# A change to a kernel

A Trainium2 kernel in raw Bass. Each change is traced through the code before it is run; then its result is given, and at the end why.

## The kernel

This version passes the check below. Parts that the changes do not touch are left out, as marked.

~~~python
from contextlib import ExitStack
import concourse.bass as bass
from concourse import mybir
F32 = mybir.dt.float32
BF16 = mybir.dt.bfloat16
I32 = mybir.dt.int32
ALU = mybir.AluOpType
ACT = mybir.ActivationFunctionType
# ... lines 9 to 15 stand in the diff
    DH = 64
    H = INNER // DH
    E, F, _ = W2.shape
    assert W1b1.shape == (E, P, F + F // P)
    T = B * S // P
    NPAIR = T // 2
    PAIRS_PER_BATCH = S // P // 2
    HC = INNER // P
    HPC = P // DH
    FC = F // P
    HL = H * L
    HALF = HL // 2
    NCH = -(-HL // P)
    LASTC = HL - (NCH - 1) * P
    BL = B * L
    SCALE = float(DH) ** -0.5
    NTOK = B * S
    REGION = NTOK
    NJ = T + E - 1
    ROW = D + 4
    MEAN, RSTD, GATE, TOKEN = D, D + 1, D + 2, D + 3
    NW = 4
    DROP = float(2 * NTOK)
    assert D == P and H % 2 == 0 and LASTC < P and 4 * P == 512
    x_rows = x.rearrange("b s d -> (b s) d")
    out_rows = out.rearrange("b s d -> (b s) d")
    x_tiles = x_rows.rearrange("(t p) d -> p t d", p=P)
    scratch = nc.dram_tensor("expert_rows", [E * REGION, ROW], F32, kind="Internal").ap()
    with ExitStack() as es:
        def sb(name, shape, dt=F32):
            return es.enter_context(nc.sbuf_tensor(name, shape, dt))
        def sem(name):
# ... lines 48 to 58 stand in the diff
        wr_sb = sb("wr_sb", [P, E])
        w2_sb = sb("w2_sb", [P, E * FC * D])
        b2_bc = sb("b2_bc", [P, E * D])
        gates = sb("gates", [P, 2])
        tg = sb("tg", [P, 2])
        bo_row = sb("bo_row", [1, D])
        bo4 = sb("bo4", [1, B, D])
        ident = sb("ident", [P, P])
# ... lines 67 to 78 stand in the diff
        mv1 = sb("mv1", [P, T, 2])
        rstd1 = sb("rstd1", [P, T])
        xn = sb("xn", [P, 2, D])
# ... lines 82 to 87 left out
        rows = sb("rows", [P, T, ROW])
# ... lines 89 to 95 stand in the diff
        xn2T = sb("xn2T", [P, 2, P])
# ... lines 97 to 107 left out
        place_f = sb("place_f", [P, 2])
        place_i = sb("place_i", [P, 2], I32)
        payload = sb("payload", [P, 2, ROW])
        cnt = sb("cnt", [P, E])
# ... lines 112 to 128 stand in the diff
        drop = sb("drop", [P, NJ])
        erows = sb("erows", [P, NJ, ROW])
        exn = sb("exn", [P, 2, D])
# ... lines 132 to 138 left out
        bank = es.enter_context(nc.psum_tensor("bank", [P, 8, 512], F32))
        PT0, PT1, ATT, MISC = 4, 5, 6, 7
# ... lines 141 to 147 stand in the diff
            return [sem(f"{name}{s}") for s in range(2)]
        def semk(name):
            return [sem(f"{name}{k}") for k in range(NW)]
        memsets, consts, setup_ready, setup_act, setup_dve, tanh_ready, bo4_ready = sems(
            "memsets", "consts", "setup_ready", "setup_act", "setup_dve", "tanh_ready", "bo4_ready")
        stats1_ready, mv1_ready, var1_ready, rstd1_ready = sems("stats1_ready", "mv1_ready", "var1_ready", "rstd1_ready")
        xn_ready, xT_ready, xnT_ready = sems("xn_ready", "xT_ready", "xnT_ready")
        scores_ready, max_ready, exp_ready = sem2("scores_ready"), sem2("max_ready"), sem2("exp_ready")
        rsum_ready, probs_ready = sem2("rsum_ready"), sem2("probs_ready")
        pT_ready, probsT_ready = sem2("pT_ready"), sem2("probsT_ready")
        attn_ready, resid_ready, stats2_ready = sem2("attn_ready"), sem2("resid_ready"), sem2("stats2_ready")
        mv2_ready, var2_ready, rstd2_ready, stats_in_rows, xn2_ready, x2T_ready, xn2T_ready = sems(
            "mv2_ready", "var2_ready", "rstd2_ready", "stats_in_rows", "xn2_ready", "x2T_ready", "xn2T_ready")
# ... lines 161 to 181 stand in the diff
            who = groups[n][3]
            count = sum(1 for g in groups[:n + 1] if g[3] == who)
            eng.wait_ge(setup_act if who == "act" else setup_dve, count)
        def group(what, index):
            return next(n for n, g in enumerate(groups) if g[:2] == (what, index))
        def last_in_bank(b, before):
            return max((n for n, g in enumerate(groups[:before]) if g[2] == b), default=None)
        def empty(eng, src_bank, what, i):
            act = eng is nc.scalar
            def copy(dst, src, scale=None):
                if act:
                    return nc.scalar.activation(dst, src, ACT.Copy, scale=1.0 if scale is None else scale)
                if scale is None:
# ... lines 195 to 208 stand in the diff
        def fixed_wait(eng):
            eng.wait_ge(consts, 1)
        def one(t, lo=0, hi=D):
            return lambda tensor: tensor[:, bass.ds(t, 1), lo:hi].rearrange("p o d -> p (o d)")
        LOOP = (3, NPAIR - 2)
        def pairs(eng, pair):
            for j in range(LOOP[0]):
                pair(j)
            with eng.Fori(*LOOP) as j:
                pair(j)
            pair(NPAIR - 2)
            pair(NPAIR - 1)
        def runs(j, lag=0, ahead=0):
            return not isinstance(j, int) or (j >= lag and j + ahead < NPAIR)
        def normalise_x(dve, p, first=False):
# ... lines 224 to 229 left out
        def copy_xT(dve, p):
            dve.wait_ge(xT_ready, p + 1)
            nc.vector.tensor_copy(xnT[:, :, :].rearrange("p i k -> p (i k)"), bank[:, MISC, 0:2 * P]).then_inc(xnT_ready, 1)
        def head_max(dve, p, s):
            dve.wait_ge(scores_ready[s], p + 1)
            nc.vector.tensor_reduce(negmax[:, s, :].rearrange("p (b h) -> p b h", b=2),
                                    bank[:, 2 * s:2 * s + 2, 0:HALF].rearrange("p b (h l) -> p b h l", l=L),
                                    AX, ALU.max, negate=True).then_inc(max_ready[s], 1)
        def invert_sums(dve, p, s):
            dve.wait_ge(exp_ready[s], p + 1)
            nc.vector.reciprocal(rsum[:, s, :], expsum[:, s, :]).then_inc(rsum_ready[s], 1)
# ... lines 241 to 260 left out
        def copy_x2T(dve, r):
            dve.wait_ge(x2T_ready, r + 1)
            nc.vector.tensor_copy(xn2T[:, :, :].rearrange("p i k -> p (i k)"), bank[:, MISC, 0:2 * P]).then_inc(xn2T_ready, 1)
# ... lines 264 to 267 left out
        def copy_logits(dve, r):
            dve.wait_ge(logits_ready, r + 1)
            nc.vector.tensor_copy(logits[:, :, :].rearrange("p i e -> p (i e)"), bank[:, MISC, 0:2 * E]).then_inc(logits_copied, 1)
        def max_logit(dve, r):
            dve.wait_ge(logits_copied, r + 1)
            nc.vector.tensor_reduce(neg_lmax[:, :], logits[:, :, :], AX, ALU.max, negate=True).then_inc(neg_lmax_ready, 1)
        def subtract_max(dve, r):
            dve.wait_ge(neg_lmax_ready, r + 1)
            if not (isinstance(r, int) and r < 1):
                dve.wait_ge(lexp_ready, r)
            nc.vector.tensor_tensor(below_max[:, :, :], logits[:, :, :], by_token(neg_lmax[:, :]), ALU.add).then_inc(below_ready, 1)
        def mark_maxima(dve, r):
            dve.wait_ge(below_ready, r + 1)
            nc.vector.scalar_tensor_tensor(is_max[:, :, :], below_max[:, :, :], 0.0, by_expert(rev[:, :]),
                                           ALU.is_equal, ALU.mult).then_inc(marks_ready, 1)
        def first_maximum(dve, r):
            dve.wait_ge(marks_ready, r + 1)
            nc.vector.tensor_reduce(first_max[:, :], is_max[:, :, :], AX, ALU.max).then_inc(first_ready, 1)
        def mark_expert(dve, r):
            dve.wait_ge(first_ready, r + 1)
            nc.vector.tensor_tensor(onehot[:, :, :], by_expert(rev[:, :]), by_token(first_max[:, :]), ALU.is_equal)\
                .then_inc(onehot_ready, 1)
        def count_tokens(dve, r, i):
            dve.wait_ge(running_ready[0], r + 1) if i else dve.wait_ge(onehot_ready, r + 1)
            nc.vector.tensor_tensor(one(2 * r + i + 1, 0, E)(running), one(2 * r + i, 0, E)(running),
                                    onehot[:, i, :], ALU.add).then_inc(running_ready[i], 1)
        def place_row(dve, r):
# ... lines 295 to 300 left out
            nc.vector.tensor_tensor(place[:, :, :], place[:, :, :], onehot[:, :, :], ALU.mult).then_inc(own_ready, 1)
            dve.wait_ge(lsum_ready, r + 1)
            nc.vector.reciprocal(lrec[:, :], lsum[:, :]).then_inc(lrec_ready, 1)
            dve.wait_ge(own_ready, r + 1)
            nc.vector.reduce_sum(place_f[:, :], place[:, :, :], AX).then_inc(sum_ready, 1)
# ... lines 306 to 320 stand in the diff
            with eng.Fori(1, (NJ - 4) // NW) as q:
                for k in range(1, NW + 1):
                    slot(NW * q + k, k % NW, q + k // NW)
            for j in range((NJ - 4) // NW * NW + 1, NJ):
                slot(j, j % NW, j // NW)
        block = es.enter_context(nc.Block())
# ... lines 327 to 342 stand in the diff
            sp.dma_start(w2_sb[:, :].rearrange("p (e c d) -> p e c d", e=E, c=FC),
                         W2.rearrange("e (c p) d -> p e c d", p=P)).then_inc(w2_in, 16)
            def load_tile(j, k):
                _, (row, w1_row) = nc.values_load_multi_w_load_instructions(
                    where_i[0:1, bass.ds(j, 1), :].rearrange("p o w -> p (o w)"), engines=[sp.engine],
                    min_val=0, max_val=E * REGION - P,
                    skip_runtime_bounds_check_because="the plan keeps every tile inside its expert's region")
                w1_row = nc.s_assert_within(w1_row, 0, (E - 1) * P, skip_runtime_bounds_check_because="an expert number times 128")
                sp.dma_start(erows[:, bass.ds(j, 1), :].rearrange("p o w -> p (o w)"),
# ... lines 352 to 360 stand in the diff
                for k in range(NW):
                    sp.wait_ge(hbias_ready[k], q)
                    load_tile(NW * q + k, k)
            for j in range(NJ // NW * NW, NJ):
                sp.wait_ge(hbias_ready[j % NW], j // NW)
# ... lines 366 to 378 stand in the diff
                                    base=0, pattern=[[1, P]], channel_multiplier=-1).then_inc(consts, 1)
            def count_up(dst, step, n, base=0, per_partition=0):
# ... lines 381 to 390 stand in the diff
            nc.gpsimd.memset(running[:, 0, :], 0.0).then_inc(consts, 1)
# ... lines 392 to 396 left out
            def normalise(p, s):
                pool.wait_ge(rsum_ready[s], p + 1)
                v = probs[:, s, 0:HL].rearrange("p (h l) -> p h l", h=H)
                nc.gpsimd.tensor_tensor(v, v, rsum[:, s, :].unsqueeze(2).to_broadcast([P, H, L]), ALU.mult)\
                    .then_inc(probs_ready[s], 1)
            def invert_std(r):
                pool.wait_ge(mv2_ready, r + 1)
                nc.gpsimd.tensor_tensor(var2[:, :].unsqueeze(2), mv2[:, :, 1:2], eps[:, :].unsqueeze(2), ALU.add)\
                    .then_inc(var2_ready, 1)
# ... lines 406 to 439 stand in the diff
                pool.wait_ge(token_ready[k], uses)
                nc.gpsimd.indirect_dma_start(out_rows, bass.IndirectOffsetOnAxis(token_i[:, k:k + 1], 0),
# ... lines 442 to 451 left out
        def _(act):
            act.dma_start(wqT[:, :, :], Wq_t.rearrange("(c p) d -> p c d", p=P)).then_inc(wq_in, 16)
            act.dma_start(gates[:, 0:1], g_xattn.rearrange("(o g) -> o g", o=1).partition_broadcast(P)).then_inc(gates_in, 16)
            act.dma_start(gates[:, 1:2], g_ffn.rearrange("(o g) -> o g", o=1).partition_broadcast(P)).then_inc(gates_in, 16)
            act.dma_start(bo_row[:, :], bo.rearrange("(o d) -> o d", o=1)).then_inc(bo_in, 16)
# ... lines 457 to 466 stand in the diff
                    act.wait_ge(pT_ready[s], p)
                for h in range(H):
                    src = bank[:, 2 * s + h // (H // 2), (h % (H // 2)) * L:(h % (H // 2) + 1) * L]
                    step = nc.scalar.activation(probs[:, s, h * L:(h + 1) * L], src, ACT.Exp,
# ... lines 471 to 478 left out
            def router_exps(r):
                act.wait_ge(below_ready, r + 1)
                if not (isinstance(r, int) and r < 1):
                    act.wait_ge(lsum_ready, r)
                nc.scalar.activation(lexp[:, :, :].rearrange("p i e -> p (i e)"),
                                     below_max[:, :, :].rearrange("p i e -> p (i e)"), ACT.Exp).then_inc(lexp_ready, 1)
# ... lines 485 to 499 stand in the diff
                    pass
                else:
                    act.wait_ge(h_ready[(k - 2) % NW], uses - (k < 2))
                nc.scalar.activation(exT[:, k % 2, :], bank[:, k % 2, 0:P], ACT.Copy).then_inc(exT_ready[k], 1)
# ... lines 504 to 520 left out
        def _(pe):
            def setup(lo, hi):
                for n in range(lo, hi):
# ... lines 524 to 541 stand in the diff
                    else:
                        for k in range(B):
                            step = nc.tensor.transpose(bank[0:LASTC, b, k * P:(k + 1) * P], vwT[:, k, (NCH - 1) * P:HL], ident[:, :])
                    step.then_inc(setup_ready, 1)
            def transpose_x(p, guard=None):
# ... lines 547 to 549 left out
                for i in range(2):
                    step = nc.tensor.transpose(bank[:, MISC, i * P:(i + 1) * P], xn[:, i, :], ident[:, :])
# ... lines 552 to 586 left out
            def transpose_x2(r, guard):
                pe.wait_ge(xn2_ready, r + 1)
                pe.wait_ge(*guard)
                for i in range(2):
                    step = nc.tensor.transpose(bank[:, MISC, i * P:(i + 1) * P], xn2[:, i, :], ident[:, :])
                step.then_inc(x2T_ready, 1)
            def router(r):
                pe.wait_ge(xn2T_ready, r + 1)
                pe.wait_ge(wr_in, 16)
                for i in range(2):
                    step = nc.tensor.matmul(bank[:, MISC, i * E:(i + 1) * E], xn2T[:, i, :], wr_sb[:, :], start=True, stop=True)
                step.then_inc(logits_ready, 1)
            def ranks(r):
# ... lines 600 to 603 left out
                nc.tensor.matmul(bank[:, MISC, 0:2 * E], ones_bf[:, :],
                                 running[:, bass.ds(2 * r, 2), :].rearrange("p i e -> p (i e)"),
                                 start=False, stop=True).then_inc(rank_ready, 1)
# ... lines 607 to 632 stand in the diff
            emptied(pe, group("A", H - 2))
# ... lines 634 to 636 left out
            pe.wait_ge(xnT_ready, 2)
            setup(len(k_side), len(groups))
# ... lines 639 to 646 stand in the diff
            pe.wait_ge(rank_read, NPAIR)
            pe.wait_ge(running_ready[1], NPAIR)
            nc.tensor.matmul(bank[:, MISC, 0:E], ones_bf[:, :], running[:, T, :], start=True, stop=True).then_inc(cnt_ready, 1)
# ... lines 650 to 682 left out
                outputs(j, k, q + 1)
# ... lines 684 to 758 stand in the diff
                subtract_max(dve, r)
                mark_maxima(dve, r)
                first_maximum(dve, r)
                mark_expert(dve, r)
                count_tokens(dve, r, 0)
# ... lines 764 to 818 stand in the diff
                dve.wait_ge(erows_in[k], 16 * uses)
                if not (k < 2 and isinstance(uses, int) and uses < 2):
# ... lines 821 to 853 left out
# ... lines 854 to 862 stand in the diff
    import numpy as _np
# ... lines 864 to 866 left out
# ... lines 867 to 873 stand in the diff
    arrays, args = {}, []
    for name in _INS:
# ... lines 876 to 885 left out
~~~

## The check

Each version is built for the chip and then run in the instruction-level simulator with its race detector on. The run must end, and the outputs must be finite and agree with the reference within bounds. A version can fail by a data race, a semaphore race, a deadlock, NaN or inf, wrong values, a read of memory that it has not written, or a refusal by the build. The simulator fills memory that was never written with NaN and refuses most reads of bytes that still belong to an earlier tile. The race detector takes semaphore waits and drains, with what follows from them, as order. Queue order serves between TensorE's matmuls and transposes, except in the row-tile case below; on another engine it does not order a compute instruction's write after an earlier compute instruction's read, whatever the distance. It also counts as data races, when nothing orders them, two engines on one PSUM bank and 32-partition quadrant, reads included; two matmuls from different row tiles of one tiling mode into one bank and quadrant; and two Pool instructions in which different Q7 cores both read or both write the same 16 partitions, the cores being counted from each operand's start partition. A wait on an engine's compute instruction covers its earlier compute instructions. Most reads of SBUF or PSUM bytes last written under another tensor's name are refused, padding included.

## Change 1, to the kernel above

~~~diff
--- before.py
+++ after.py
@@ -9,7 +9,7 @@
 AX = mybir.AxisListType.X
 P = 128
 EPS = 1e-5
-def flamingo_block(nc, x, ctx_t, g_xattn, g_ffn, Wq_t, Wk, Wv, Wo, bo, Wr, W1b1, W2, b2, out):
+def flamingo_block(nc, x, ctx_t, g_xattn, g_ffn, Wq_t, Wk_t, Wv_t, Wo, bo, Wr, W1b1, W2, b2, out):
     B, S, D = x.shape
     C, _, L = ctx_t.shape
     INNER = Wq_t.shape[0]
@@ -48,11 +48,11 @@
             return es.enter_context(nc.semaphore(name))
         ctxT = sb("ctxT", [C, BL])
         wqT = sb("wqT", [P, HC, P])
-        wk_sb = sb("wk_sb", [C, INNER])
-        wv_sb = sb("wv_sb", [C, INNER])
+        wkT = sb("wkT", [P, HC, C])
+        wvT = sb("wvT", [P, HC, C])
         wo_sb = sb("wo_sb", [P, HC, D])
-        kT = sb("kT", [P, HC, BL])
-        vT = sb("vT", [P, HC, BL])
+        qk = sb("qk", [C, H, D])
+        vo = sb("vo", [C, H, D])
         A = sb("A", [P, B * HL])
         vwT = sb("vwT", [P, B, HL])
         vw = sb("vw", [P, B, NCH, D])
@@ -67,12 +67,13 @@
         tri = sb("tri", [P, P], BF16)
         ones_bf = sb("ones_bf", [P, P], BF16)
         rev = sb("rev", [P, E])
-        expert_no = sb("expert_no", [P, E])
         region_no = sb("region_no", [P, E])
         ones8 = sb("ones8", [P, E])
         tile_edge = sb("tile_edge", [P, T])
         tile_no = sb("tile_no", [P, NJ])
+        tile_row = sb("tile_row", [P, NJ])
         part_no = sb("part_no", [P, 1])
+        gelu_warm = sb("gelu_warm", [P, 1])
         pad = sb("pad", [P, ROW])
         x_sb = sb("x_sb", [P, T, D])
         stats1 = sb("stats1", [P, T, 6])
@@ -89,7 +90,6 @@
         stats2 = sb("stats2", [P, 2, 6])
         mv2 = sb("mv2", [P, 2, 2])
         var2 = sb("var2", [P, 2])
-        rstd2 = sb("rstd2", [P, 2])
         xn2 = sb("xn2", [P, 2, D])
         eps = sb("eps", [P, 2])
         minus_half = sb("minus_half", [P, T])
@@ -112,17 +112,18 @@
         above = sb("above", [P, E, T])
         ntiles = sb("ntiles", [P, E])
         cum_in = sb("cum_in", [P, E])
-        cum_ex = sb("cum_ex", [P, E])
-        sel = sb("sel", [P, NJ, E])
-        sel2 = sb("sel2", [P, NJ, E])
-        picked = sb("picked", [P, 3, NJ, E])
+        deltas = sb("deltas", [P, 3, E - 1])
+        passed = sb("passed", [P, NJ, E - 1])
+        picked = sb("picked", [P, 3, NJ, E - 1])
         pick = sb("pick", [P, 3, NJ])
         wanted = sb("wanted", [P, NJ])
+        first_free = sb("first_free", [P, 1])
         last_start = sb("last_start", [P, NJ])
         start = sb("start", [P, NJ])
         low = sb("low", [P, NJ])
         high = sb("high", [P, NJ])
-        row_f = sb("row_f", [P, NJ])
+        not_below = sb("not_below", [P, NJ])
+        own = sb("own", [P, NJ])
         where_i = sb("where_i", [P, NJ, 2], I32)
         w2_at_i = sb("w2_at_i", [P, NJ], I32)
         b2_at_i = sb("b2_at_i", [P, NJ], I32)
@@ -141,7 +142,7 @@
         ctx_in, wq_in, wk_in, wv_in, wo_in = (sem(n) for n in ("ctx_in", "wq_in", "wk_in", "wv_in", "wo_in"))
         x_in = [sem(f"x_in{b}") for b in range(B)]
         gates_in, wr_in, bo_in, b2_in, w2_in = (sem(n) for n in ("gates_in", "wr_in", "bo_in", "b2_in", "w2_in"))
-        pads_out, bias_row_in = sem("pads_out"), sem("bias_row_in")
+        bias_row_in = sem("bias_row_in")
         def sems(*names):
             return [sem(n) for n in names]
         def sem2(name):
@@ -161,21 +162,22 @@
         logits_ready, logits_copied, neg_lmax_ready, below_ready, marks_ready, first_ready, onehot_ready = sems(
             "logits_ready", "logits_copied", "neg_lmax_ready", "below_ready", "marks_ready", "first_ready", "onehot_ready")
         running_ready, lexp_ready = sem2("running_ready"), sem("lexp_ready")
-        lsum_ready, lrec_ready, gate_ready, payload_ready = sems("lsum_ready", "lrec_ready", "gate_ready", "payload_ready")
-        rank_ready, rank_read, own_ready, sum_ready, place_ready = sems(
-            "rank_ready", "rank_read", "own_ready", "sum_ready", "place_ready")
-        scattered = sem2("scattered")
+        lsum_ready, lrec_ready, gate_ready = sems("lsum_ready", "lrec_ready", "gate_ready")
+        rank_ready, rank_read, own_ready, sum_ready = sems("rank_ready", "rank_read", "own_ready", "sum_ready")
+        payload_ready = sem2("payload_ready")
+        regions_written = sem2("regions_written")
         cnt_ready, plan_step = sem("cnt_ready"), sem("plan_step")
         erows_in, w1_in = semk("erows_in"), semk("w1_in")
         exn_ready, exT_psum, exT_ready = semk("exn_ready"), semk("exT_psum"), semk("exT_ready")
         h_ready, hbias_ready, hid_ready = semk("h_ready"), semk("hbias_ready"), semk("hid_ready")
         y_ready, ybias_ready, token_ready, eout_ready, stored = (
             semk("y_ready"), semk("ybias_ready"), semk("token_ready"), semk("eout_ready"), semk("stored"))
-        k_side = [("kT", c, c, ("dve", "act")[c % 2]) for c in range(HC)]
-        k_side += [("A", h, (4 + h) % 8, ("dve", "act")[h % 2]) for h in range(H)]
-        v_side = [("vT", c, 4 + c, "dve") for c in range(HC)]
-        v_side += [("vwT", h, 4 + h % 4, "dve") for h in range(H)]
-        v_side += [("vw", b, 4 + b, "dve") for b in range(B)]
+        HPB = 4
+        k_side = [("qk", i, i, ("dve", "act")[i % 2]) for i in range(H // HPB)]
+        k_side += [("A", h, (2 + h) % 8, ("dve", "act")[h % 2]) for h in range(H)]
+        v_side = [("vo", i, 4 + i, "dve") for i in range(H // HPB)]
+        v_side += [("vwT", h, 4 + (2 + h) % 4, ("dve", "act")[h % 2]) for h in range(H)]
+        v_side += [("vw", b, 4 + b, ("dve", "act")[b % 2]) for b in range(B)]
         v_side += [("vw_last", 0, 4, "dve")]
         groups = k_side + v_side
         def emptied(eng, n):
@@ -195,14 +197,14 @@
                     return nc.vector.tensor_copy(dst, src)
                 return nc.vector.tensor_scalar(dst, src, scale, None, ALU.mult)
             per_b = bank[:, src_bank, 0:BL].rearrange("p (b l) -> p b l", b=B)
-            if what == "kT":
-                return copy(kT[:, i, :], bank[:, src_bank, 0:BL], SCALE)
+            if what == "qk":
+                return copy(qk[:, i * HPB:(i + 1) * HPB, :].rearrange("c h d -> c (h d)"), bank[0:C, src_bank, :], SCALE)
             if what == "A":
                 return copy(A[:, :].rearrange("p (b h l) -> p b h l", b=B, h=H)[:, :, i, :], per_b)
-            if what == "vT":
-                return copy(vT[:, i, :], bank[:, src_bank, 0:BL])
+            if what == "vo":
+                return copy(vo[:, i * HPB:(i + 1) * HPB, :].rearrange("c h d -> c (h d)"), bank[0:C, src_bank, :], tg[0:C, 0:1])
             if what == "vwT":
-                return copy(vwT[:, :, i * L:(i + 1) * L], per_b, tg[:, 0:1])
+                return copy(vwT[:, :, i * L:(i + 1) * L], per_b)
             if what == "vw":
                 return copy(vw[:, i, 0:NCH - 1, :].rearrange("p c d -> p (c d)"), bank[:, src_bank, :])
             return copy(vw[0:LASTC, :, NCH - 1, :], bank[0:LASTC, src_bank, :].rearrange("p (b d) -> p b d", b=B))
@@ -306,15 +308,13 @@
             dve.wait_ge(lrec_ready, r + 1)
             nc.vector.tensor_scalar(rows[:, bass.ds(2 * r, 2), GATE:GATE + 1], lrec[:, :].unsqueeze(2), tg[:, 1:2], None,
                                     ALU.mult).then_inc(gate_ready, 1)
-        def send_payload(dve, r):
-            if not (isinstance(r, int) and r < 1):
-                for i in range(2):
-                    dve.wait_ge(scattered[i], 16 * r)
+        def send_payload(dve, r, i):
+            dve.wait_ge(regions_written[i], 16 * (r + E // 2))
             dve.wait_ge(sum_ready, r + 1)
-            nc.vector.tensor_copy(place_i[:, :], place_f[:, :]).then_inc(place_ready, 1)
+            nc.vector.tensor_copy(place_i[:, i:i + 1], place_f[:, i:i + 1])
             dve.wait_ge(gate_ready, r + 1)
             dve.wait_ge(stats_in_rows, r + 1)
-            nc.vector.tensor_copy(payload[:, :, :], rows[:, bass.ds(2 * r, 2), :]).then_inc(payload_ready, 1)
+            nc.vector.tensor_copy(payload[:, i, :], one(2 * r + i, 0, ROW)(rows)).then_inc(payload_ready[i], 1)
         def slots(eng, slot):
             for j in range(NW + 1):
                 slot(j, j % NW, j // NW)
@@ -327,16 +327,16 @@
         @block.sync
         def _(sp):
             per = S // P
+            sp.dma_start(wkT[:, :, :], Wk_t.rearrange("(i p) c -> p i c", p=P)).then_inc(wk_in, 16)
             sp.dma_start(ctxT[:, :], ctx_t.rearrange("c b l -> c (b l)")).then_inc(ctx_in, 16)
-            sp.dma_start(wk_sb[:, :], Wk).then_inc(wk_in, 16)
             sp.dma_start(x_sb[:, 0:per, :], x_tiles[:, 0:per, :]).then_inc(x_in[0], 16)
-            sp.dma_start(wv_sb[:, :], Wv).then_inc(wv_in, 16)
+            sp.dma_start(wvT[:, :, :], Wv_t.rearrange("(i p) c -> p i c", p=P)).then_inc(wv_in, 16)
             sp.dma_start(wo_sb[:, :, :], Wo.rearrange("(c p) d -> p c d", p=P)).then_inc(wo_in, 16)
             for b in range(1, B):
                 sp.dma_start(x_sb[:, b * per:(b + 1) * per, :], x_tiles[:, b * per:(b + 1) * per, :]).then_inc(x_in[b], 16)
             sp.wait_ge(memsets, 4)
             for e in range(E):
-                sp.dma_start(scratch[e * REGION:e * REGION + P, :], pad[:, :]).then_inc(pads_out, 16)
+                sp.dma_start(scratch[e * REGION:e * REGION + P, :], pad[:, :]).then_inc(regions_written[e % 2], 16)
             sp.wait_ge(bo4_ready, 1)
             sp.dma_start(vw[LASTC:LASTC + 1, :, NCH - 1, :], bo4[:, :, :]).then_inc(bias_row_in, 16)
             sp.dma_start(b2_bc[:, :], b2.rearrange("(o e) d -> o (e d)", o=1).partition_broadcast(P)).then_inc(b2_in, 16)
@@ -352,9 +352,9 @@
                              scratch[bass.ds(row, P), :]).then_inc(erows_in[k], 16)
                 sp.dma_start(w1_sb[:, k, :], W1b1.rearrange("e p f -> (e p) f")[bass.ds(w1_row, P), :])\
                     .then_inc(w1_in[k], 16)
-            sp.wait_ge(plan_step, PLAN_STEPS)
-            for s in range(2):
-                sp.wait_ge(scattered[s], 16 * NPAIR)
+            sp.wait_ge(plan_step, ROWS_PLANNED)
+            for i in range(2):
+                sp.wait_ge(regions_written[i], 16 * (NPAIR + E // 2))
             for j in range(NW):
                 load_tile(j, j)
             with sp.Fori(1, NJ // NW) as q:
@@ -366,13 +366,13 @@
                 load_tile(j, j % NW)
         @block.gpsimd
         def _(pool):
+            nc.gpsimd.memset(ones_bf[:, :], 1.0).then_inc(memsets, 1)
             nc.gpsimd.memset(ident[:, :], 0.0).then_inc(memsets, 1)
             nc.gpsimd.memset(tri[:, :], 1.0).then_inc(memsets, 1)
-            nc.gpsimd.memset(ones_bf[:, :], 1.0).then_inc(memsets, 1)
             nc.gpsimd.memset(pad[:, :], 0.0).then_inc(memsets, 1)
             nc.gpsimd.memset(minus_half[:, :], -0.5).then_inc(consts, 1)
             nc.gpsimd.memset(eps[:, :], EPS).then_inc(consts, 1)
-            pool.wait_ge(memsets, 2)
+            pool.wait_ge(memsets, 3)
             nc.gpsimd.affine_select(out=ident[:, :], in_=ident[:, :], compare_op=ALU.not_equal, fill=1.0,
                                     base=0, pattern=[[-1, P]], channel_multiplier=1).then_inc(consts, 1)
             nc.gpsimd.affine_select(out=tri[:, :], in_=tri[:, :], compare_op=ALU.is_gt, fill=0.0,
@@ -381,10 +381,10 @@
                 nc.gpsimd.iota(dst, [[step, n]], base=base, channel_multiplier=per_partition,
                                allow_small_or_imprecise_dtypes=True).then_inc(consts, 1)
             count_up(rev[:, :], -1, E, base=E)
-            count_up(expert_no[:, :], 1, E)
             count_up(region_no[:, :], REGION, E)
             count_up(tile_edge[:, :], P, T)
             count_up(tile_no[:, :], 1, NJ)
+            count_up(tile_row[:, :], P, NJ)
             count_up(part_no[:, :], 0, 1, per_partition=1)
             count_up(rows[:, :, TOKEN:TOKEN + 1].rearrange("p t o -> p (t o)"), P, T, per_partition=1)
             nc.gpsimd.memset(ones8[:, :], 1.0).then_inc(consts, 1)
@@ -406,34 +406,36 @@
                 pool.wait_ge(var2_ready, r + 1)
                 nc.gpsimd.tensor_tensor(mv2[:, :, 1:2], var2[:, :].unsqueeze(2), minus_half[:, 0:2].unsqueeze(2), ALU.pow)\
                     .then_inc(rstd2_ready, 1)
-            def scatter(pairs_placed):
+            def scatter(i, placed):
                 fixed_wait(pool)
-                pool.wait_ge(place_ready, pairs_placed)
-                pool.wait_ge(payload_ready, pairs_placed)
-                for i in range(2):
-                    nc.gpsimd.indirect_dma_start(scratch, bass.IndirectOffsetOnAxis(place_i[:, i:i + 1], 0),
-                                                 payload[:, i, :], None,
-                                                 bounds_check=E * REGION - 1, oob_is_err=False)\
-                        .then_inc(scattered[i], 16)
+                pool.wait_ge(payload_ready[i], placed)
+                nc.gpsimd.indirect_dma_start(scratch, bass.IndirectOffsetOnAxis(place_i[:, i:i + 1], 0),
+                                             payload[:, i, :], None,
+                                             bounds_check=E * REGION - 1, oob_is_err=False)\
+                    .then_inc(regions_written[i], 16)
             def pair(j, placed):
+                normalise(j, 0)
+                if runs(j, lag=3):
+                    scatter(0, placed)
                 normalise(j, 1)
                 if runs(j, lag=1):
                     invert_std(j - 1)
-                if runs(j, lag=2):
-                    scatter(placed)
-                if runs(j, ahead=1):
-                    normalise(j + 1, 0)
-            normalise(0, 0)
-            pool.wait_ge(pads_out, 16 * E)
+                if runs(j, lag=3):
+                    scatter(1, placed)
+            for i in range(2):
+                pool.wait_ge(regions_written[i], 16 * E // 2)
             for j in range(LOOP[0]):
-                pair(j, j - 1)
-            with pool.Fori(LOOP[0] - 1, LOOP[1] - 1) as placed:
-                pair(placed + 1, placed)
-            pair(NPAIR - 2, NPAIR - 3)
-            pair(NPAIR - 1, NPAIR - 2)
+                pair(j, j - 2)
+            with pool.Fori(LOOP[0] - 2, LOOP[1] - 2) as placed:
+                pair(placed + 2, placed)
+            pair(NPAIR - 2, NPAIR - 4)
+            pair(NPAIR - 1, NPAIR - 3)
+            scatter(0, NPAIR - 2)
+            scatter(1, NPAIR - 2)
             invert_std(NPAIR - 1)
-            scatter(NPAIR - 1)
-            scatter(NPAIR)
+            for placed in (NPAIR - 1, NPAIR):
+                for i in range(2):
+                    scatter(i, placed)
             def store(k, uses):
                 fixed_wait(pool)
                 pool.wait_ge(eout_ready[k], uses)
@@ -457,10 +459,12 @@
             act.dma_start(wr_sb[:, :], Wr).then_inc(wr_in, 16)
             act.wait_ge(gates_in, 32)
             nc.scalar.activation(tg[:, :], gates[:, :], ACT.Tanh).then_inc(tanh_ready, 1)
-            for n, (what, i, b, who) in enumerate(groups):
-                if who == "act":
-                    act.wait_ge(setup_ready, n + 1)
-                    empty(nc.scalar, b, what, i).then_inc(setup_act, 1)
+            def empty_groups(lo, hi):
+                for n in range(lo, hi):
+                    what, i, b, who = groups[n]
+                    if who == "act":
+                        act.wait_ge(setup_ready, n + 1)
+                        empty(nc.scalar, b, what, i).then_inc(setup_act, 1)
             def exps(p, s):
                 act.wait_ge(max_ready[s], p + 1)
                 if not (isinstance(p, int) and p < 1):
@@ -485,15 +489,18 @@
             def pair(j):
                 exps(j, 1)
                 copy_probsT(j, 0)
+                if runs(j, ahead=1):
+                    exps(j + 1, 0)
                 if runs(j, lag=2):
                     router_exps(j - 2)
-                if runs(j, ahead=1):
-                    exps(j + 1, 0)
                 copy_probsT(j, 1)
+            empty_groups(0, len(k_side))
             exps(0, 0)
+            empty_groups(len(k_side), len(groups))
             pairs(act, pair)
             router_exps(NPAIR - 2)
             router_exps(NPAIR - 1)
+            nc.scalar.activation(gelu_warm[:, :], ident[:, 0:1], ACT.Gelu)
             def copy_rowsT(k, uses):
                 act.wait_ge(exT_psum[k], uses)
                 if k < 2 and isinstance(uses, int) and uses < 2:
@@ -524,18 +531,21 @@
                     what, i, b, _ = groups[n]
                     if (prev := last_in_bank(b, n)) is not None:
                         emptied(pe, prev)
-                    if what in ("kT", "vT"):
-                        pe.wait_ge(wk_in if what == "kT" else wv_in, 16)
+                    if what in ("qk", "vo"):
+                        pe.wait_ge(wk_in if what == "qk" else wv_in, 16)
+                        pe.wait_ge(wq_in if what == "qk" else wo_in, 16)
+                        w, m = (wkT, wqT) if what == "qk" else (wvT, wo_sb)
+                        for h in range(HPB):
+                            c, at = (i * HPB + h) // HPC, (i * HPB + h) % HPC * DH
+                            step = nc.tensor.matmul(bank[0:C, b, h * D:(h + 1) * D], w[at:at + DH, c, :], m[at:at + DH, c, :],
+                                                    start=True, stop=True)
+                    elif what in ("A", "vwT"):
+                        emptied(pe, group("qk" if what == "A" else "vo", i // HPB))
                         pe.wait_ge(ctx_in, 16)
-                        w = wk_sb if what == "kT" else wv_sb
-                        step = nc.tensor.matmul(bank[:, b, 0:BL], w[:, i * P:(i + 1) * P], ctxT[:, :], start=True, stop=True)
-                    elif what in ("A", "vwT"):
-                        c, at = i // HPC, (i % HPC) * DH
-                        emptied(pe, group("kT" if what == "A" else "vT", c))
-                        pe.wait_ge(wq_in if what == "A" else wo_in, 16)
-                        w, m = (wqT, kT) if what == "A" else (wo_sb, vT)
-                        step = nc.tensor.matmul(bank[:, b, 0:BL], w[at:at + DH, c, :], m[at:at + DH, c, :], start=True, stop=True)
+                        w = qk if what == "A" else vo
+                        step = nc.tensor.matmul(bank[:, b, 0:BL], w[:, i, :], ctxT[:, :], start=True, stop=True)
                     elif what == "vw":
+                        emptied(pe, group("vwT", H - 2))
                         emptied(pe, group("vwT", H - 1))
                         for c in range(NCH - 1):
                             step = nc.tensor.transpose(bank[:, b, c * P:(c + 1) * P], vwT[:, i, c * P:(c + 1) * P], ident[:, :])
@@ -607,26 +617,31 @@
             def pair(j):
                 if runs(j, ahead=1):
                     scores(j + 1, 0)
+                if runs(j, lag=2):
+                    transpose_x2(j - 2, (rank_read, j - 2) if runs(j, lag=3) else (xnT_ready, j + 2))
                 transpose_probs(j, 0)
-                if runs(j, lag=2):
-                    ranks(j - 2)
                 if runs(j, lag=1):
                     attend(j - 1, 1)
+                if runs(j, lag=2):
+                    router(j - 2)
                 if runs(j, ahead=1):
                     scores(j + 1, 1)
                 if runs(j, ahead=2):
-                    transpose_x(j + 2, (rank_read, j - 1) if runs(j, lag=2) else (xnT_ready, j + 2))
+                    transpose_x(j + 2, (logits_copied, j - 1) if runs(j, lag=2) else (xnT_ready, j + 2))
                 transpose_probs(j, 1)
-                if runs(j, lag=1):
-                    transpose_x2(j - 1, (xnT_ready, j + 3) if runs(j, ahead=2) else (rank_read, j - 1))
                 attend(j, 0)
-                if runs(j, lag=1):
-                    router(j - 1)
+                if runs(j, lag=2):
+                    if runs(j, ahead=2):
+                        pe.wait_ge(xnT_ready, j + 3)
+                    ranks(j - 2)
+            pe.wait_ge(memsets, 1)
+            for _ in range(9):
+                nc.tensor.matmul(bank[:, MISC, :], ones_bf[:, :], ones_bf[:, :].unsqueeze(1).to_broadcast([P, 4, P]),
+                                 start=True, stop=True)
             pe.wait_ge(consts, CONSTS)
             setup(0, len(k_side))
-            transpose_x(0, (setup_dve if groups[last_in_bank(MISC, len(k_side))][3] == "dve" else setup_act,
-                            sum(1 for g in groups[:last_in_bank(MISC, len(k_side)) + 1]
-                                if g[3] == groups[last_in_bank(MISC, len(k_side))][3])))
+            emptied(pe, last_in_bank(MISC, len(k_side)))
+            transpose_x(0)
             for b in range(4):
                 emptied(pe, last_in_bank(b, len(k_side)))
             emptied(pe, group("A", H - 1))
@@ -639,8 +654,10 @@
             emptied(pe, last_in_bank(MISC, len(groups)))
             pairs(pe, pair)
             r = NPAIR - 1
+            transpose_x2(r - 1, (rank_read, r - 1))
+            attend(r, 1)
+            router(r - 1)
             ranks(r - 1)
-            attend(r, 1)
             transpose_x2(r, (rank_read, r))
             router(r)
             ranks(r)
@@ -684,75 +701,88 @@
             slots(pe, slot)
         @block.vector
         def _(dve):
-            for n, (lo, hi) in enumerate(((0, S // P), (S // P, T))):
-                for b in range(lo * P // S, hi * P // S):
-                    dve.wait_ge(x_in[b], 16)
-                with dve.Fori(lo, hi) as t:
-                    nc.vector.bn_stats(one(t, 0, 6)(stats1), one(t)(x_sb)).then_inc(stats1_ready, 1)
+            def statistics(t):
+                nc.vector.bn_stats(stats1[:, t, :], x_sb[:, t, :]).then_inc(stats1_ready, 1)
+            def aggregate(lo, hi):
                 for t in range(lo, hi):
                     dve.wait_ge(stats1_ready, t + 1)
                     nc.vector.bn_aggr(mv1[:, t, :], stats1[:, t, :]).then_inc(mv1_ready, 1)
                 dve.wait_ge(mv1_ready, hi)
-                nc.vector.tensor_scalar(rstd1[:, lo:hi].unsqueeze(2), mv1[:, lo:hi, 1:2], EPS, None, ALU.add).then_inc(var1_ready, 1)
-                if n == 0:
-                    empty_some = [g for g in range(len(k_side)) if groups[g][3] == "dve"]
-                    for g in empty_some:
-                        dve.wait_ge(setup_ready, g + 1)
-                        empty(nc.vector, groups[g][2], *groups[g][:2]).then_inc(setup_dve, 1)
-                        if g == empty_some[1]:
-                            dve.wait_ge(rstd1_ready, 1)
-                            normalise_x(dve, 0, True)
-                    copy_xT(dve, 0)
-                    normalise_x(dve, 1)
-                    head_max(dve, 0, 0)
-                    head_max(dve, 0, 1)
-                    copy_xT(dve, 1)
-                    dve.wait_ge(bo_in, 16)
-                    dve.wait_ge(tanh_ready, 1)
-                    nc.vector.tensor_scalar(bo4[:, :, :], bo_row[:, :].unsqueeze(1).to_broadcast([1, B, D]), tg[0:1, 0:1],
-                                            None, ALU.mult).then_inc(bo4_ready, 1)
-                    for g in range(len(k_side), len(groups)):
-                        if g == group("vwT", 0):
-                            invert_sums(dve, 0, 0)
-                        dve.wait_ge(setup_ready, g + 1)
-                        empty(nc.vector, groups[g][2], *groups[g][:2]).then_inc(setup_dve, 1)
+                nc.vector.tensor_scalar(rstd1[:, lo:hi].unsqueeze(2), mv1[:, lo:hi, 1:2], EPS, None, ALU.add)\
+                    .then_inc(var1_ready, 1)
+            def empty_group(g):
+                dve.wait_ge(setup_ready, g + 1)
+                empty(nc.vector, groups[g][2], *groups[g][:2]).then_inc(setup_dve, 1)
+            TB = S // P
+            dve.wait_ge(x_in[0], 16)
+            for t in range(TB):
+                statistics(t)
+            aggregate(0, TB)
+            k_dve = [g for g in range(len(k_side)) if groups[g][3] == "dve"]
+            assert len(k_dve) == B + 1
+            for n, g in enumerate(k_dve):
+                empty_group(g)
+                if n == 1:
+                    dve.wait_ge(rstd1_ready, 1)
+                    normalise_x(dve, 0, True)
+                if n >= 1 and n < B:
+                    dve.wait_ge(x_in[n], 16)
+                    for t in range(n * TB, (n + 1) * TB):
+                        statistics(t)
+            copy_xT(dve, 0)
+            normalise_x(dve, 1)
+            aggregate(TB, T)
+            head_max(dve, 0, 0)
+            head_max(dve, 0, 1)
+            copy_xT(dve, 1)
+            dve.wait_ge(bo_in, 16)
+            dve.wait_ge(tanh_ready, 1)
+            nc.vector.tensor_scalar(bo4[:, :, :], bo_row[:, :].unsqueeze(1).to_broadcast([1, B, D]), tg[0:1, 0:1],
+                                    None, ALU.mult).then_inc(bo4_ready, 1)
+            for g in range(len(k_side), len(groups)):
+                if g == group("vwT", 2):
+                    invert_sums(dve, 0, 0)
+                if groups[g][3] == "dve":
+                    empty_group(g)
             dve.wait_ge(rstd1_ready, 2)
             dve.wait_ge(consts, CONSTS)
             def pair(j):
-                r = j - 2
-                if runs(j, lag=2):
-                    copy_logits(dve, r)
-                    max_logit(dve, r)
-                if runs(j, ahead=2):
-                    normalise_x(dve, j + 2)
-                if runs(j, lag=2):
-                    subtract_max(dve, r)
+                if not (isinstance(j, int) and j < 1):
+                    invert_sums(dve, j, 0)
+                if runs(j, lag=1):
+                    residual(dve, j - 1, 0)
+                if runs(j, lag=3):
+                    place_row(dve, j - 3)
+                    send_payload(dve, j - 3, 0)
                 if runs(j, ahead=1):
                     head_max(dve, j + 1, 0)
                 if runs(j, lag=2):
-                    mark_maxima(dve, r)
-                    first_maximum(dve, r)
-                    mark_expert(dve, r)
-                    count_tokens(dve, r, 0)
-                    count_tokens(dve, r, 1)
+                    copy_x2T(dve, j - 2)
+                if runs(j, ahead=2):
+                    normalise_x(dve, j + 2)
                 invert_sums(dve, j, 1)
-                if runs(j, lag=2):
-                    place_row(dve, r)
+                if runs(j, lag=3):
+                    send_payload(dve, j - 3, 1)
                 if runs(j, lag=1):
                     residual(dve, j - 1, 1)
                     aggregate_x2(dve, j - 1)
                 if runs(j, lag=2):
-                    send_payload(dve, r)
+                    copy_logits(dve, j - 2)
                 if runs(j, ahead=1):
                     head_max(dve, j + 1, 1)
+                if runs(j, lag=2):
+                    max_logit(dve, j - 2)
                 if runs(j, ahead=2):
                     copy_xT(dve, j + 2)
+                if runs(j, lag=2):
+                    subtract_max(dve, j - 2)
+                    mark_maxima(dve, j - 2)
+                    first_maximum(dve, j - 2)
+                    mark_expert(dve, j - 2)
+                    count_tokens(dve, j - 2, 0)
+                    count_tokens(dve, j - 2, 1)
                 if runs(j, lag=1):
                     normalise_x2(dve, j - 1)
-                    copy_x2T(dve, j - 1)
-                if runs(j, ahead=1):
-                    invert_sums(dve, j + 1, 0)
-                residual(dve, j, 0)
             def route(r):
                 copy_logits(dve, r)
                 max_logit(dve, r)
@@ -764,55 +794,72 @@
                 count_tokens(dve, r, 1)
             pairs(dve, pair)
             r = NPAIR - 1
-            route(r - 1)
-            place_row(dve, r - 1)
-            send_payload(dve, r - 1)
+            residual(dve, r, 0)
+            place_row(dve, r - 2)
+            for i in range(2):
+                send_payload(dve, r - 2, i)
+            copy_x2T(dve, r - 1)
             residual(dve, r, 1)
             aggregate_x2(dve, r)
+            route(r - 1)
             normalise_x2(dve, r)
+            place_row(dve, r - 1)
             copy_x2T(dve, r)
+            for i in range(2):
+                send_payload(dve, r - 1, i)
             route(r)
             place_row(dve, r)
-            send_payload(dve, r)
-            done = [0]
+            for i in range(2):
+                send_payload(dve, r, i)
+            steps = [0]
             def plan(step):
                 step.then_inc(plan_step, 1)
-                done[0] += 1
-                dve.wait_ge(plan_step, done[0])
-            def over_tiles(v):
-                return v.unsqueeze(1).to_broadcast([P, NJ, E])
-            by_tile = tile_no[:, :].unsqueeze(2).to_broadcast([P, NJ, E])
+                steps[0] += 1
+            def need():
+                dve.wait_ge(plan_step, steps[0])
             dve.wait_ge(cnt_ready, 1)
+            plan(nc.vector.tensor_tensor(above[:, :, :], bank[:, MISC, 0:E].unsqueeze(2).to_broadcast([P, E, T]),
+                                         tile_edge[:, :].unsqueeze(1).to_broadcast([P, E, T]), ALU.is_gt))
             plan(nc.vector.tensor_copy(cnt[:, :], bank[:, MISC, 0:E]))
-            plan(nc.vector.tensor_tensor(above[:, :, :], cnt[:, :].unsqueeze(2).to_broadcast([P, E, T]),
-                                         tile_edge[:, :].unsqueeze(1).to_broadcast([P, E, T]), ALU.is_gt))
+            need()
             plan(nc.vector.reduce_sum(ntiles[:, :], above[:, :, :], AX))
+            plan(nc.vector.tensor_copy(deltas[:, 0, :], ones8[:, 0:E - 1]))
+            plan(nc.vector.tensor_tensor(deltas[:, 2, :], cnt[:, 1:E], cnt[:, 0:E - 1], ALU.subtract))
+            need()
             plan(nc.vector.tensor_tensor_scan(cum_in[:, :], ones8[:, :], ntiles[:, :], 0.0, ALU.mult, ALU.add))
-            plan(nc.vector.tensor_tensor(cum_ex[:, :], cum_in[:, :], ntiles[:, :], ALU.subtract))
-            plan(nc.vector.tensor_tensor(sel[:, :, :], by_tile, over_tiles(cum_ex[:, :]), ALU.is_ge))
-            plan(nc.vector.tensor_tensor(sel2[:, :, :], by_tile, over_tiles(cum_in[:, :]), ALU.is_lt))
-            plan(nc.vector.tensor_tensor(sel[:, :, :], sel[:, :, :], sel2[:, :, :], ALU.mult))
-            plan(nc.vector.tensor_tensor(picked[:, 0, :, :], sel[:, :, :], over_tiles(cum_ex[:, :]), ALU.mult))
-            plan(nc.vector.tensor_tensor(picked[:, 1, :, :], sel[:, :, :], over_tiles(cnt[:, :]), ALU.mult))
-            plan(nc.vector.tensor_tensor(picked[:, 2, :, :], sel[:, :, :], over_tiles(expert_no[:, :]), ALU.mult))
+            plan(nc.vector.tensor_scalar(deltas[:, 1, :], ntiles[:, 0:E - 1], float(P), None, ALU.mult))
+            plan(nc.vector.tensor_scalar(first_free[:, :], cnt[:, 0:1], float(-P), None, ALU.add))
+            need()
+            plan(nc.vector.tensor_tensor(passed[:, :, :], tile_no[:, :].unsqueeze(2).to_broadcast([P, NJ, E - 1]),
+                                         cum_in[:, 0:E - 1].unsqueeze(1).to_broadcast([P, NJ, E - 1]), ALU.is_ge))
+            need()
+            plan(nc.vector.tensor_tensor(picked[:, :, :, :], passed[:, :, :].unsqueeze(1).to_broadcast([P, 3, NJ, E - 1]),
+                                         deltas[:, :, :].unsqueeze(2).to_broadcast([P, 3, NJ, E - 1]), ALU.mult))
+            need()
             plan(nc.vector.reduce_sum(pick[:, :, :], picked[:, :, :, :], AX))
-            first_tile, count, expert = pick[:, 0, :], pick[:, 1, :], pick[:, 2, :]
-            plan(nc.vector.tensor_tensor(wanted[:, :], tile_no[:, :], first_tile, ALU.subtract))
-            plan(nc.vector.tensor_scalar(wanted[:, :], wanted[:, :], float(P), None, ALU.mult))
-            plan(nc.vector.tensor_scalar(last_start[:, :], count, float(-P), 0.0, ALU.add, ALU.max))
+            need()
+            expert, first_row, count_change = pick[:, 0, :], pick[:, 1, :], pick[:, 2, :]
+            plan(nc.vector.tensor_scalar(last_start[:, :], count_change, first_free[:, :], 0.0, ALU.add, ALU.max))
+            plan(nc.vector.tensor_tensor(wanted[:, :], tile_row[:, :], first_row, ALU.subtract))
+            plan(nc.vector.tensor_scalar(where_i[:, :, 1:2], expert.unsqueeze(2), float(P), None, ALU.mult))
+            need()
             plan(nc.vector.tensor_tensor(start[:, :], wanted[:, :], last_start[:, :], ALU.min))
-            plan(nc.vector.scalar_tensor_tensor(row_f[:, :], expert, float(REGION), start[:, :], ALU.mult, ALU.add))
-            plan(nc.vector.tensor_copy(where_i[:, :, 0:1], row_f[:, :].unsqueeze(2)))
-            plan(nc.vector.tensor_scalar(where_i[:, :, 1:2], expert.unsqueeze(2), float(P), None, ALU.mult))
+            need()
+            plan(nc.vector.scalar_tensor_tensor(where_i[:, :, 0:1], expert.unsqueeze(2), float(REGION),
+                                                start[:, :].unsqueeze(2), ALU.mult, ALU.add))
+            assert steps[0] == ROWS_PLANNED
             plan(nc.vector.tensor_scalar(w2_at_i[:, :], expert, float(FC * D), None, ALU.mult))
             plan(nc.vector.tensor_scalar(b2_at_i[:, :], expert, float(D), None, ALU.mult))
             plan(nc.vector.tensor_tensor(low[:, :], wanted[:, :], start[:, :], ALU.subtract))
-            plan(nc.vector.tensor_tensor(high[:, :], count, start[:, :], ALU.subtract))
-            plan(nc.vector.tensor_scalar(low[:, :], low[:, :], part_no[:, :], None, ALU.is_le))
-            plan(nc.vector.tensor_scalar(high[:, :], high[:, :], part_no[:, :], None, ALU.is_gt))
-            plan(nc.vector.tensor_tensor(drop[:, :], low[:, :], high[:, :], ALU.mult))
-            plan(nc.vector.tensor_scalar(drop[:, :], drop[:, :], -DROP, DROP, ALU.mult, ALU.add))
-            assert done[0] == PLAN_STEPS
+            plan(nc.vector.scalar_tensor_tensor(high[:, :], count_change, cnt[:, 0:1], start[:, :], ALU.add, ALU.subtract))
+            need()
+            plan(nc.vector.tensor_scalar(not_below[:, :], low[:, :], part_no[:, :], None, ALU.is_le))
+            need()
+            plan(nc.vector.scalar_tensor_tensor(own[:, :], high[:, :], part_no[:, :], not_below[:, :], ALU.is_gt, ALU.mult))
+            need()
+            plan(nc.vector.tensor_scalar(drop[:, :], own[:, :], -DROP, DROP, ALU.mult, ALU.add))
+            need()
+            assert steps[0] == PLAN_STEPS
             def erow(j, lo, hi):
                 return one(j, lo, hi)(erows)
             def normalise_rows(j, k, uses):
@@ -854,9 +901,10 @@
             add_b1(0, 1)
             slots(dve, slot)
             finish(NJ - 1, (NJ - 1) % NW, (NJ - 1) // NW + 1)
-PLAN_STEPS = 27
+ROWS_PLANNED = 16
+PLAN_STEPS = 23
 CONSTS = 14
-_INS = ['x', 'ctx_t', 'g_xattn', 'g_ffn', 'Wq_t', 'L0_xattn_Wk', 'L0_xattn_Wv', 'L0_xattn_Wo', 'L0_xattn_bo',
+_INS = ['x', 'ctx_t', 'g_xattn', 'g_ffn', 'Wq_t', 'Wk_t', 'Wv_t', 'L0_xattn_Wo', 'L0_xattn_bo',
         'L0_ffn_Wr', 'W1b1', 'L0_ffn_W2', 'L0_ffn_b2']
 _OUTS = [((4, 512, 128), 'float32')]
 def kernel(**inputs):
@@ -867,7 +915,8 @@
     b1 = _np.asarray(inputs['L0_ffn_b1'])
     laid = dict(inputs)
     laid['ctx_t'] = _np.asarray(inputs['ctx_768']).transpose(2, 0, 1)
-    laid['Wq_t'] = _np.asarray(inputs['L0_xattn_Wq']).T
+    for name in ('Wq', 'Wk', 'Wv'):
+        laid[name + '_t'] = _np.asarray(inputs['L0_xattn_' + name]).T
     laid['W1b1'] = _np.concatenate(
         [_np.asarray(inputs['L0_ffn_W1']), b1.reshape(b1.shape[0], -1, 128).transpose(0, 2, 1)], axis=2)
     nc = _bacc.Bacc("TRN2", target_bir_lowering=False, num_devices=1)
~~~

### Trace

1. Hunks in order.
- Signature, tiles: `wkT`, `wvT` [P, HC, C], `qk`, `vo` [C, H, D] replace `wk_sb`, `wv_sb`, `kT`, `vT`; new plan tiles, `tile_row`, `gelu_warm`; `rstd2`, `expert_no` go.
- Semaphores: `pads_out` and `scattered` merge into `regions_written[2]`; `payload_ready` becomes two; `place_ready` goes.
- `groups`: HPB = 4, new banks, and ScalarE takes some v-side groups.
- `empty`: "qk" and "vo" copy `bank[0:C, src_bank, :]`; `tg` scaling moves to "vo".
- `send_payload` works per half i.
- SP: load order, pad increments, `ROWS_PLANNED` wait.
- Pool: memset order, iotas, scatter at lag 3.
- ScalarE: `empty_groups` split around `exps(0, 0)`; a Gelu warm-up.
- TensorE: new qk/vo matmuls, pair reorder on MISC, nine warm-up matmuls, `transpose_x(0)` without guard.
- VectorE: prologue, pair, tail and plan rewritten.
- Host: transposed Wk, Wv.

2. Sizes. `_OUTS` gives B = 4, S = 512, D = 128, so T = 16, NPAIR = 8, HPC = 2. `k_side` has H/4 "qk" groups and H "A" groups, alternately dve. With H = 8: qk0, A0, A2, A4, A6 are 5 = B + 1, so `assert len(k_dve) == B + 1` holds. `ones8` suggests E = 8. "vw" fills NCH - 1 = 4 chunks, so HL lies between 513 and 639; L = 77 fits, with BL = 308.

3. The qk matmuls. Group ("qk", 0) has b = 0. For h = 0..3:
- h = 0: c = 0, at = 0, operands on partitions 0:64, output `bank[0:C, 0, 0:128]`.
- h = 1: c = 0, at = 64, partitions 64:128, output columns 128:256 of bank 0.
- h = 2: c = 1, at = 0, columns 256:384.
- h = 3: c = 1, at = 64, columns 384:512.
All have K = 64 and M = C, so they share one tiling mode. The Trainium skill, "TensorE: Matmul & The Clock Gate", says that the row of the tile position follows the start partition of `lhsT` and `rhs`. So h = 0 is row tile 0 and h = 1 is row tile 64.

4. Do two row tiles write one bank and quadrant without order? Every output starts at PSUM partition 0 of bank `b`, so quadrant 0 at least is shared. The loop `for h in range(HPB):` holds only the matmul; `wait_ge` on `wk_in` and `wq_in` stands before it, and `step.then_inc(setup_ready, 1)` after it. No wait lies between h = 0 and h = 1. The Trainium skill, "PSUM — Partial Sum Buffer", says that different row tiles may not use one bank at the same time and that disjoint columns do not help. The check withdraws queue order across row tiles and counts this as a data race. In the old code each K = 64 matmul ("A", h) had a bank to itself, `(4 + h) % 8`, reused only after `emptied(pe, prev)`. The race is certain on every schedule, in group 0, and repeats in qk1 (bank 1), vo0 (bank 4) and vo1 (bank 5).

5. Can the build refuse first? C is not printed as a number. The old `ctxT = sb("ctxT", [C, BL])` already bounds it by 128, so `bank[0:C, ...]` and `qk` are legal. Each output has N = 128 fp32 within a bank. The warm-up has bf16 operands, a moving operand of [128, 4, 128] = 512 columns and a whole bank of output. Its middle step is zero; the Trainium skill does not say whether the builder takes that, so it is a small open risk. `above` reads one PSUM input only. `first_free` and `cnt[:, 0:1]` are [P, 1] SBUF scalars. `picked` has three free dims. `guard=None` is the default of `transpose_x`, whose use of it is left out. SBUF: `qk` and `vo` take 4 KiB per partition each against about 4.8 KiB for `kT` and `vT`.

6. What runs before group 0? The warm-up waits `memsets >= 1`, and `ones_bf` is now the first memset, so the read is ordered. It writes MISC = bank 7 with full-array matmuls, each `start=True`; the next writer is A5 at (2 + 5) % 8 = 7, with K = C from partition 0, in queue order. No other engine touches bank 7 until `setup_ready` reaches 8. Pool's `wait_ge(memsets, 3)` covers `ident` and `tri`, now second and third. `CONSTS` stays 14, as `expert_no` leaves and `tile_row` arrives.

7. Remaining setup. A0..A5 use banks 2..7; A6 and A7 use 0 and 1 after `emptied(pe, prev)`. "A" reads `qk[:, i, :]` after `emptied(pe, group("qk", i // HPB))`. "vo" reads `tg` on VectorE after `dve.wait_ge(tanh_ready, 1)`. "vw" waits for vwT6 (dve) and vwT7 (act), which cover each engine's earlier copies. `transpose_x(0)` follows the emptying of A5. These close.

8. `regions_written`. Eight pads add 16 · 4 = 64 to each semaphore. Pool waits `16 * E // 2` = 64 before any scatter, so no scatter increment can fill that count. `send_payload(0, i)` waits 64; r = 1 waits 80, the first scatter; r = 7 waits 176. Only one scatter per half is in flight, since the next needs `payload_ready[i]`. SP waits 16 · 12 = 192 = 64 + 8 · 16. Pool's `placed` at j = 3 is 1, matching r = 0; j = 7 gives 5, and the tail gives 6, 7, 8. The `place_i` copy has no increment, but the wait on the later payload copy covers it.

9. MISC in the steady pair j. `transpose_x2(j-2)` waits `rank_read >= j-2`, raised by `place_row(j-3)`. `router(j-2)` waits `xn2T_ready`. `transpose_x(j+2)` waits `logits_copied >= j-1`. `ranks(j-2)` waits `xnT_ready >= j+3`. At j = 6 and 7 the guard drops; the waits of `ranks` itself are left out, and a wait on the one-hot or running counts would follow `copy_logits`. Cross-engine order in the new VectorE pair also rests on left-out lines of `residual` and `attend`, and is not settled here.

10. The plan. Counting `plan` calls between `need()`: 2, 3, 3, 1, 1, 1, 3, 1, then 1 gives 16 = `ROWS_PLANNED`; then 4, 1, 1, 1 give 23 = `PLAN_STEPS`. Each read follows a `need()` after its writer: `low` and `high` read `start`, written before the preceding `need()`. `gelu_warm` reads `ident`, written long before, and nothing reads the result.

11. Weighing. The fault of step 4 is certain, and falls on the first setup group, after memsets, loads and the warm-up. The broadcast operand of step 5 is a possible refusal that would come earlier, but no printed rule forbids it. The open items of step 9 come later. The forecast is a data race: matmuls from row tiles 0 and 64 into PSUM bank 0.

Verdict before the run: it fails with a data race (chance of passing: 6 in 100).

### Result

The version failed with a data race.

~~~text
PsumBankConflict: PSUM bank conflict (core 0): PE WRITE(bank) and the earlier PE WRITE(bank) both use PSUM bank 0, partitions 0-31, and nothing orders them: the earlier instruction is PE instruction #10 and engine PE is only synchronized with PE instructions through #0. PSUM collision: two Tensor Engine matmuls from different row tiles (stationary operands at SBUF partitions 0 and 64, tiling mode 64x128) write the same PSUM bank quadrant (partitions 0-95 and 0-95) without ordering. The PE array runs different row tiles of one tiling mode concurrently; on trn2 this is NRT error 1004 (PSUM_COLLISION) at 4 or more fp32 columns per matmul and silently wrong sums at 1-2 columns.
Prior Instruction I-843 :  PE Matmult wait:S[wq_in]>=16 out=[dt.float32@bank_set:[[4096, 96], [1, 128]]] in=[dt.float32@wqT_set:[[512, 64], [1, 128]], dt.float32@wkT_set:[[384, 64], [1, 96]]] start_tensor_calc=True stop_tensor_calc=True tile_size=(64, 128) tile_position=(0, 0) 
Current Instruction I-844 :  PE Matmult out=[dt.float32@bank_set+128:[[4096, 96], [1, 128]]] in=[dt.float32@wqT_set+32768:[[512, 64], [1, 128]], dt.float32@wkT_set+24576:[[384, 64], [1, 96]]] start_tensor_calc=True stop_tensor_calc=True tile_size=(64, 128) tile_position=(64, 0) 
~~~

## Trying a fix

Step 4 found it. I-843 is `h = 0` of qk0 at `tile_position=(0, 0)`, I-844 is `h = 1` at `(64, 0)`; both write bank 0, partitions 0-95, in 64x128 mode. A repair must give each row tile its own bank, in "vo" likewise.

~~~diff
--- before.py
+++ after.py
@@ -537,12 +537,12 @@
                         w, m = (wkT, wqT) if what == "qk" else (wvT, wo_sb)
                         for h in range(HPB):
-                            c, at = (i * HPB + h) // HPC, (i * HPB + h) % HPC * DH
-                            step = nc.tensor.matmul(bank[0:C, b, h * D:(h + 1) * D], w[at:at + DH, c, :], m[at:at + DH, c, :],
+                            at = i * DH
+                            step = nc.tensor.matmul(bank[0:C, b, h * D:(h + 1) * D], w[at:at + DH, h, :], m[at:at + DH, h, :],
                                                     start=True, stop=True)
                     elif what in ("A", "vwT"):
-                        emptied(pe, group("qk" if what == "A" else "vo", i // HPB))
+                        emptied(pe, group("qk" if what == "A" else "vo", i % HPC))
                         pe.wait_ge(ctx_in, 16)
                         w = qk if what == "A" else vo
-                        step = nc.tensor.matmul(bank[:, b, 0:BL], w[:, i, :], ctxT[:, :], start=True, stop=True)
+                        step = nc.tensor.matmul(bank[:, b, 0:BL], w[:, i % HPC * HPB + i // HPC, :], ctxT[:, :], start=True, stop=True)
                     elif what == "vw":
                         emptied(pe, group("vwT", H - 2))
~~~

Group i now holds only heads at partition 64 * i: row tile 0 fills banks 0 and 4, row tile 64 banks 1 and 5. Head n is stored at n % 2 * 4 + n // 2, which the "A" and "vwT" reads use, and they wait for group n % 2. Both groups precede every reader, so no deadlock arises. The rewritten pair order and first uses of banks 4 to 6, resting on left-out waits, are the main remaining risk. Chance of passing: 77 in 100.

The patched version stopped with an error in the simulator.

~~~text
RuntimeError: Attempt to update semaphore #175 regions_written0 in software dma but it must start at 0 and instead its value is 64
~~~

### A second try, on top of the first

The run shows no `PsumBankConflict` any more: the first fault is gone, and another that it hid now shows. The message says that `regions_written0` holds 64 when a software DMA first updates it, where it must start at 0. The lines recount so: SP's pad loads raise `regions_written[e % 2]` by 16 for each expert, and with E = 8 four of them, 4 * 16 = 64, go to index 0. Pool waits for those 64 before its first `scatter`, whose `indirect_dma_start` is a software DMA on that same semaphore. The change set this off by merging `pads_out` and `scattered`; `regions_written[1]` has the same fault. The pads need a semaphore of their own, and every count on `regions_written` must lose the pad share. This restores the earlier pad signalling and keeps the scatters per half.

~~~diff
--- before.py
+++ after.py
@@ -143,5 +143,5 @@
         x_in = [sem(f"x_in{b}") for b in range(B)]
         gates_in, wr_in, bo_in, b2_in, w2_in = (sem(n) for n in ("gates_in", "wr_in", "bo_in", "b2_in", "w2_in"))
-        bias_row_in = sem("bias_row_in")
+        pads_out, bias_row_in = sem("pads_out"), sem("bias_row_in")
         def sems(*names):
             return [sem(n) for n in names]
@@ -310,5 +310,5 @@
                                     ALU.mult).then_inc(gate_ready, 1)
         def send_payload(dve, r, i):
-            dve.wait_ge(regions_written[i], 16 * (r + E // 2))
+            dve.wait_ge(regions_written[i], 16 * r)
             dve.wait_ge(sum_ready, r + 1)
             nc.vector.tensor_copy(place_i[:, i:i + 1], place_f[:, i:i + 1])
@@ -337,5 +337,5 @@
             sp.wait_ge(memsets, 4)
             for e in range(E):
-                sp.dma_start(scratch[e * REGION:e * REGION + P, :], pad[:, :]).then_inc(regions_written[e % 2], 16)
+                sp.dma_start(scratch[e * REGION:e * REGION + P, :], pad[:, :]).then_inc(pads_out, 16)
             sp.wait_ge(bo4_ready, 1)
             sp.dma_start(vw[LASTC:LASTC + 1, :, NCH - 1, :], bo4[:, :, :]).then_inc(bias_row_in, 16)
@@ -355,5 +355,5 @@
             sp.wait_ge(plan_step, ROWS_PLANNED)
             for i in range(2):
-                sp.wait_ge(regions_written[i], 16 * (NPAIR + E // 2))
+                sp.wait_ge(regions_written[i], 16 * NPAIR)
             for j in range(NW):
                 load_tile(j, j)
@@ -423,6 +423,5 @@
                 if runs(j, lag=3):
                     scatter(1, placed)
-            for i in range(2):
-                pool.wait_ge(regions_written[i], 16 * E // 2)
+            pool.wait_ge(pads_out, 16 * E)
             for j in range(LOOP[0]):
                 pair(j, j - 2)
~~~

Pool now raises `regions_written` alone, from 0, and still waits for all eight pads, 128, before any scatter. VectorE waits 16 * r for the r scatters already issued; SP waits 16 * 8 = 128. For r = 0, reached inside the loop at j = 3, the wait is for 0 and passes at once, with nothing yet to protect. That zero count from a register is a small risk; later stages of the rewritten routing, not yet run, weigh more. Chance of passing: 80 in 100.

The patched version passed the check.

The run confirms both mends together, not on a chip: each row tile has its own bank, and scatters count from 0. The patch cures both faults and gives up only the merging of the pad count. "A repair must give each row tile its own bank" is too strong: a semaphore wait between them would also order them. "SP's pad loads" are writes to `scratch`. The first try's doubt on banks 4 to 6 rested on left-out waits, and the passing run did not bear it out.

## Why change 1 failed

The rule that decides the first fault is in the message and in the Trainium skill, "PSUM — Partial Sum Buffer", which agree: matmuls from different row tiles of one tiling mode may not write one bank and quadrant together, even on disjoint columns.

Before the change the K = 64 matmuls stood one per group, in bank `(4 + h) % 8` for "A" and `4 + h % 4` for "vwT", reused only after `emptied(pe, prev)`.

The second fault breaks another rule. The Trainium skill, "DMA: Bandwidth & Descriptors", asks for a dedicated semaphore that is 0 at its first DMA use, and the simulator held the software DMA to it. Before the change, `scattered` was raised by Pool's scatters alone and `pads_out` by SP's pads.

On a chip. The first fault would do harm: that PSUM page gives error 1004 at 4 or more fp32 columns, and these matmuls write 128.

The trace in hindsight. The forecast was right, by the real cause of the first failure; steps 3 and 4 decided it. Step 2 inferred H = 8 from the assert, and the message's `wqT_set` row of 512 confirms HC = 4. E = 8 was a guess that the 64 on `regions_written0` now bears out; L = 77 stays unprinted. The doubt of step 5 is settled: the build accepted the broadcast warm-up operand. Step 9 rested on left-out lines; the patched version ran through them and passed. Step 8 counted the merged `regions_written` rightly for order, but did not ask what a software DMA requires of its semaphore at the first update, and so missed the second fault.

To carry over. When several matmuls with K below 128 are packed into one PSUM bank, list the start partition of each one's operands; two row tiles of one tiling mode in the same bank and quadrant need a semaphore wait or an explicit drain between them, or separate banks or quadrants. A semaphore used by software DMAs must be 0 at the first software DMA's update; a merge of semaphores can break that.
